# A change to a kernel

A Trainium2 kernel in raw Bass for eight cores. Each change is traced through the code before it is run; then its result is given, and at the end why.

## The inputs

From the reference program:

~~~python
kernel_name = 'mk_recurrent_d1_jaxref_4096_84cf19'
def setup_inputs(seed: int = 0):
    np.random.seed(seed)
    _w = jnp.asarray
    def _L0_attn_setup():
        import math
        import jax, jax.numpy as jnp
        import numpy as np
        NUM_HEADS = 32
        HIDDEN = 4096
        HEAD_DIM = HIDDEN // NUM_HEADS
        NEG_INF = -1e+30
        def _alibi_slopes(n: int) -> jnp.ndarray:
            cp2 = 2 ** math.floor(math.log2(n))
            base = 2.0 ** (-2.0 ** (-(math.log2(cp2) - 3)))
            slopes = base ** np.arange(1, cp2 + 1, dtype=np.float64)
            if cp2 != n:
                extra_base = 2.0 ** (-2.0 ** (-(math.log2(2 * cp2) - 3)))
                rem = min(cp2, n - cp2)
                extra = extra_base ** np.arange(1, 1 + 2 * rem, 2, dtype=np.float64)
                slopes = np.concatenate([slopes, extra])
            return jnp.asarray(slopes, dtype=jnp.float32)
        key = jax.random.key(seed)
        k1, k2, k3 = jax.random.split(key, 3)
        B, S = (2, 2048)
        hidden_states = jax.random.normal(k1, (B, S, HIDDEN), dtype=jnp.float32)
        Wqkv = jax.random.normal(k2, (HIDDEN, NUM_HEADS * HEAD_DIM + 2 * HEAD_DIM), dtype=jnp.float32) * 0.02
        Wo = jax.random.normal(k3, (HIDDEN, HIDDEN), dtype=jnp.float32) * 0.02
        return {'hidden_states': hidden_states, 'Wqkv': Wqkv, 'Wo': Wo}
    _L0_attn_in = _L0_attn_setup()
    def _L0_ffn_setup():
        import jax, jax.numpy as jnp
        import numpy as np
        HIDDEN = 4096
        INTER = 11008
        SPARSITY = 0.5
        def _ternary_weight(key, out_dim, in_dim, sparsity):
            k_mask, k_sign = jax.random.split(key)
            nonzero = jax.random.bernoulli(k_mask, 1.0 - sparsity, (out_dim, in_dim))
            sign = jnp.where(jax.random.bernoulli(k_sign, 0.5, (out_dim, in_dim)), 1.0, -1.0)
            return (nonzero * sign).astype(jnp.float32)
        key = jax.random.key(seed)
        kx, kg, ku, kd, ksg, ksu, ksd = jax.random.split(key, 7)
        x = jax.random.normal(kx, (4, 2048, HIDDEN), dtype=jnp.float32)
        Wg = _ternary_weight(kg, INTER, HIDDEN, SPARSITY)
        Wu = _ternary_weight(ku, INTER, HIDDEN, SPARSITY)
        Wd = _ternary_weight(kd, HIDDEN, INTER, SPARSITY)
        ag = jax.random.uniform(ksg, (INTER,), dtype=jnp.float32, minval=0.5, maxval=1.5) / np.sqrt(HIDDEN)
        au = jax.random.uniform(ksu, (INTER,), dtype=jnp.float32, minval=0.5, maxval=1.5) / np.sqrt(HIDDEN)
        ad = jax.random.uniform(ksd, (HIDDEN,), dtype=jnp.float32, minval=0.5, maxval=1.5) / np.sqrt(INTER)
        return {'x': x, 'Wg': Wg, 'Wu': Wu, 'Wd': Wd, 'ag': ag, 'au': au, 'ad': ad}
    _L0_ffn_in = _L0_ffn_setup()
    _d = {
        "L0_attn_hidden_states": _L0_attn_in["hidden_states"],
        "L0_attn_Wqkv": _L0_attn_in["Wqkv"],
        "L0_attn_Wo": _L0_attn_in["Wo"],
        "L0_ffn_Wg": _L0_ffn_in["Wg"],
        "L0_ffn_Wu": _L0_ffn_in["Wu"],
        "L0_ffn_Wd": _L0_ffn_in["Wd"],
        "L0_ffn_ag": _L0_ffn_in["ag"],
        "L0_ffn_au": _L0_ffn_in["au"],
        "L0_ffn_ad": _L0_ffn_in["ad"],
    }
    _x0 = _d["L0_attn_hidden_states"]
    _d["L0_attn_hidden_states"] = jax.random.normal(jax.random.fold_in(jax.random.key(seed), 1), (2, 4096, 4096), dtype=_x0.dtype)
    del _x0
    return _d
~~~

## The kernel

This version passes the check below. Parts that the changes do not touch are left out, as marked.

~~~python
import math
from contextlib import ExitStack
import numpy as np
import concourse.bass as bass
import concourse.mybir as mybir
from concourse.bass_utils import run_bass_kernel_spmd
F32 = mybir.dt.float32
BF16 = mybir.dt.bfloat16
AF = mybir.ActivationFunctionType
ALU = mybir.AluOpType
AX = mybir.AxisListType
B, S, HID, NH, DH, INTER = 2, 4096, 4096, 32, 128, 11008
HC = HID // 128
IC = INTER // 128
NBLK = S // 128
OWN = 32
TQ = NBLK * OWN
OTH = 128 - OWN
SCALE = 1.0 / math.sqrt(DH)
EPS = 1e-5
# ... lines 21 to 27 stand in the diff
    slopes = base ** np.arange(1, cp2 + 1, dtype=np.float64)
    if cp2 != n:
        extra_base = 2.0 ** (-(2.0 ** (-(math.log2(2 * cp2) - 3))))
        rem = min(cp2, n - cp2)
        extra = extra_base ** np.arange(1, 1 + 2 * rem, 2, dtype=np.float64)
        slopes = np.concatenate([slopes, extra])
    return slopes.astype(np.float64)
SLOPES = _alibi_slopes()
NCH = (16, 32)
def width(half, c):
    return 512 - 32 * (c - 16 * half) if c >= 16 * half else 512
UOFF = ([], [])
UTOT = []
for _h in (0, 1):
    _o = 0
    for _c in range(NCH[_h]):
        UOFF[_h].append(_o)
        _o += width(_h, _c)
    UTOT.append(_o)
def cum(n):
    return 48 * (n // 2) + 16 * (n % 2)
def slot_chunk(n, t):
    if n < 0 or n >= NU:
        return None
    if n % 2 == 1:
        return t
    return t // 2 if t % 2 == 0 else None
M = {}
_c = 16512
def _put(name, nbytes):
    global _c
    M[name] = _c
    _c = (_c + nbytes + 31) // 32 * 32
_put("ones_bf", 256); _put("I_bf", 256); _put("idf", 512)
_put("ag_t", 344); _put("au_t", 344); _put("ad_t", 128)
_put("kpos", 128); _put("skp", 256); _put("mask", 128)
_put("bst", 384); _put("mv", 16); _put("varp", 8); _put("lcol", 8); _put("rstd", 8)
_put("mx", 16); _put("mhi", 8); _put("mlo", 8)
assert _c <= 19840, _c
M["xn"] = 19840
M["ktsb"] = 85376
M["vk"] = 93568
M["u0"] = 101760
M["u1"] = 119168
# ... lines 72 to 81 stand in the diff
M["xntok"] = 134528
M["vT"] = 150912
M["wkv"] = 159104
M["xcv"] = 175488
assert M["xcv"] + 49152 <= 229344
M["atT"] = 101760
M["wo"] = 167296
M["sst"] = 183680
M["hA"] = 19840
M["hB"] = 191872
M["hC"] = 101760
M["wd"] = 159104
M["gE"] = 181632
M["sE"] = 183680
M["xE"] = 187776
assert M["xE"] + 4096 <= 191872 and M["hB"] + 18 * 2048 <= 229344
WDP = ((0, 22), (22, 44), (44, 65), (65, 86))
# ... lines 99 to 106 stand in the diff
        if i + 1 < 32:
            ev.append(("ln", i + 1))
        ev.append(("nm", i))
        for g in range(8):
            ev.append(("tr", i, g))
        if i in (3, 7):
            ev.append(("kv", i // 4))
        if i >= 8 and (i - 8) % 3 == 2:
# ... lines 115 to 129 stand in the diff
    def din(name, shape):
        return nc.dram_tensor(name, shape, F32, kind="ExternalInput").ap()
    x_own = din("x_own", [TQ, HID])
    x_oth = din("x_oth", [S - TQ, HID])
    x_ownT = din("x_ownT", [HC, 128, TQ])
    wq4 = din("wq4", [NH, 128, HC, 128])
    wkv4 = din("wkv4", [2, 128, HC, 128])
    wg4 = din("wg4", [IC, 128, HC, 128])
    wu4 = din("wu4", [IC, 128, HC, 128])
    wd4 = din("wd4", [HC, 128, IC, 128])
    wo4 = din("wo4", [HC, 128, NH, 128])
    agd = din("agd", [128, IC])
    aud = din("aud", [128, IC])
    addv = din("addv", [128, HC])
    kposd = din("kposd", [128, NBLK])
    maskd = din("maskd", [128, OWN])
    ident = din("ident", [128, 128])
    outT = nc.dram_tensor("outT", [HC, 128, TQ], F32, kind="ExternalOutput").ap()
    h_d = nc.dram_tensor("h_d", [IC, 128, TQ], BF16, kind="Internal").ap()
    at_d = nc.dram_tensor("at_d", [NH, 128, TQ], BF16, kind="Internal").ap()
    s_d = nc.dram_tensor("s_d", [HC, 128, TQ], F32, kind="Internal").ap()
    def sb(name, shape, dt, at=None, off=0):
        return nc.alloc_sbuf_tensor_at(name, shape, dt, offset=M[at or name] + off).ap()
# ... lines 153 to 155 left out
    ag_t = sb("ag_t", [128, IC], F32)
    au_t = sb("au_t", [128, IC], F32)
    ad_t = sb("ad_t", [128, HC], F32)
    kpos = sb("kpos", [128, NBLK], F32)
    skp = sb("skp", [128, 2, NBLK], F32)
    mask = sb("mask", [128, OWN], F32)
    bst = sb("bst", [128, 2, 48], F32)
    mv = sb("mv", [128, 2, 2], F32)
    varp = sb("varp", [128, 2, 1], F32)
    lcol = sb("lcol", [128, 2, 1], F32)
    rstd = sb("rstd", [128, 2, 1], F32)
    mx = sb("mx", [128, 4], F32)
    mhi = sb("mhi", [128, 4], BF16)
    mlo = sb("mlo", [128, 4], BF16)
    xn = sb("xn", [128, HC, TQ], BF16)
    ktsb = sb("ktsb", [128, S], BF16)
    vk = sb("vk", [128, NBLK, 128], BF16)
    ub = [sb("u0", [128, UTOT[0]], F32), sb("u1", [128, UTOT[1]], F32)]
    pb = [sb("p0", [128, 2 * UTOT[0]], BF16, at="u0"),
          sb("p1", [128, 2 * UTOT[1]], BF16, at="u1")]
# ... lines 176 to 185 stand in the diff
    xntok = sb("xntok", [128, 2, HID], BF16)
    vT = sb("vT", [128, S], BF16)
    wkv = sb("wkv", [128, 2, HC, 128], BF16)
    xcv = [sb(f"xcv{i}", [128, HC, 384], BF16, at="xcv", off=i * 24576) for i in (0, 1)]
    atT = sb("atT", [128, NH, TQ], BF16)
    wo = sb("wo", [128, 2, HC, 128], BF16)
    sst = sb("sst", [128, 2, TQ], F32)
    hreg = {"hA": (sb("hA", [128, 40, TQ], BF16), 0),
            "hB": (sb("hB", [128, 18, TQ], BF16), 40),
            "hC": (sb("hC", [128, 28, TQ], BF16), 58)}
    wd = sb("wd", [128, 4, 22, 128], BF16)
    gE = sb("gE", [128, 512], F32)
    sE = sb("sE", [128, 2, 512], F32)
    xE = sb("xE", [128, 2, 512], F32)
    def hview(ic, half):
        reg = "hA" if ic < 40 else "hB" if ic < 58 else "hC"
        t, o = hreg[reg]
        return t[:, ic - o, 512 * half:512 * half + 512]
    ktv = ktsb.rearrange("d (j r) -> d j r", r=128)
    vTv = vT.rearrange("d (j r) -> d j r", r=128)
    P = nc.alloc_psum_tensor("P", [128, 8, 512], F32).ap()
    est = ExitStack()
    SM = {}
# ... lines 209 to 217 stand in the diff
    names += [f"hl{j}" for j in range(len(HLOADS))]
    for s_ in names:
        SM[s_] = est.enter_context(nc.semaphore("s_" + s_))
    sched = schedule()
    with nc.Block() as block:
        @block.sync
        def _(q):
            consts = ((idf, ident), (ag_t, agd), (au_t, aud), (ad_t, addv), (kpos, kposd),
                      (mask, maskd))
            for j, (dst, src) in enumerate(consts):
                q.dma_start(dst[:], src[:, :]).then_inc(SM[f"c{j}"], 16)
            for i in range(32):
                if i >= 2:
                    q.wait_ge(SM["xn"], i - 1)
# ... lines 232 to 255 stand in the diff
                            h_d[lo:hi, :, :].rearrange("c p t -> p c t")
                            ).then_inc(SM[f"hl{j}"], 16)
            for oc in range(HC):
                q.wait_ge(SM["oa"], oc + 1)
                q.wait_ge(SM["ob"], oc + 1)
                q.dma_start(s_d[oc, :, :], sst[:, oc % 2, :]).then_inc(SM[f"sd{oc % 2}"], 16)
            for j, (reg, lo, hi) in enumerate(HLOADS):
                if j >= 6:
                    t, o = hreg[reg]
                    q.dma_start(t[:, lo - o:hi - o, :],
                                h_d[lo:hi, :, :].rearrange("c p t -> p c t")
                                ).then_inc(SM[f"hl{j}"], 16)
            q.wait_ge(SM["sd0"], 16 * 16)
            q.wait_ge(SM["sd1"], 16 * 16)
            for e in range(2 * HC + 2):
                if e >= 2:
                    oc, half = (e - 2) // 2, e % 2
                    q.wait_ge(SM["o"], e - 1)
                    q.dma_start(outT[oc, :, 512 * half:512 * half + 512], xE[:, half, :]
                                ).then_inc(SM[f"out{half}"], 16)
                if e < 2 * HC:
                    oc, half = e // 2, e % 2
                    q.dma_start(sE[:, half, :], s_d[oc, :, 512 * half:512 * half + 512]
                                ).then_inc(SM[f"sl{half}"], 16)
                    if e >= 2:
                        q.wait_ge(SM[f"out{half}"], 16 * oc)
                    q.dma_start(xE[:, half, :], x_ownT[oc, :, 512 * half:512 * half + 512]
                                ).then_inc(SM[f"xl{half}"], 16)
            q.wait_ge(SM["out0"], 16 * HC)
            q.wait_ge(SM["out1"], 16 * HC)
        @block.gpsimd
        def _(g):
            g.dma_start(I_bf[:], ident[:, :]).then_inc(SM["c6"], 16)
            for f in range(2):
# ... lines 290 to 311 stand in the diff
                        g.wait_ge(SM["dm"], 4 * (oc - 1) + pc + 1)
                    g.dma_start(wd[:, pc, 0:hi - lo, :], wd4[oc, :, lo:hi, :]
                                ).then_inc(SM[f"wd{pc}"], 16)
        @block.tensor
        def _(t):
            t.wait_ge(SM["c6"], 16)
            t.wait_ge(SM["c0"], 16)
            t.wait_ge(SM["ones"], 1)
            def tr(i, g):
                k = 8 * i + g
                t.wait_ge(SM["xn"], i + 1)
                if k >= 2:
                    t.wait_ge(SM["trev"], k - 1)
                for c in range(4):
                    cc = 4 * g + c
                    ins = t.matmul(P[:, S_BK[k % 2], c * 128:(c + 1) * 128],
                                   xntok[:, i % 2, cc * 128:(cc + 1) * 128], I_bf[:],
                                   start=True, stop=True)
                ins.then_inc(SM["trp"], 1)
            def kv(x):
# ... lines 332 to 335 left out
                for f in range(2):
                    for cc in range(HC):
                        if x < 2:
                            out = P[:, (PV_BK, RS_BK)[f], :]
                            rhs = xn[:, cc, 512 * x:512 * x + 512]
                        else:
                            out = P[:, (PV_BK, RS_BK)[f], 0:384]
                            rhs = xcv[x % 2][:, cc, :]
                        ins = t.matmul(out, wkv[:, f, cc, :], rhs,
                                       start=(cc == 0), stop=(cc == HC - 1))
                    ins.then_inc(SM["kv"], 1)
            def vt(q):
                t.wait_ge(SM["kve"], 20)
                if q >= 2:
                    t.wait_ge(SM["vte"], q - 1)
                else:
                    t.wait_ge(SM["trev"], 256)
                for c in range(4):
                    j = 4 * q + c
# ... lines 355 to 377 stand in the diff
                        t.wait_ge(SM["mxr"], n)
                elif c == 1 and n >= 1:
                    t.wait_ge(SM["mbe"], n)
                if k >= 2:
                    t.wait_ge(SM["u"], k - 1)
                t.matmul(P[:, S_BK[k % 2], 0:N], ktsb[:, c * 128:(c + 1) * 128],
                         qt[:, h % 2, 512 * half + 512 - N:512 * half + 512],
                         start=True, stop=True).then_inc(SM["s"], 1)
            def weigh(n, c):
                half = n % 2
                k = cum(n) + c
                N = width(half, c)
                first, last_c = c == 0, c == NCH[half] - 1
                t.wait_ge(SM["p"], k + 1)
                if first and n >= 1:
                    t.wait_ge(SM["at"], n)
                pr = pb[half][:, 2 * UOFF[half][c]:2 * UOFF[half][c] + N]
                t.matmul(P[:, PV_BK, 512 - N:512], vk[:, c, :], pr, start=first, stop=last_c)
                t.matmul(P[:, RS_BK, 512 - N:512], ones_bf[:], pr, start=first, stop=last_c
                         ).then_inc(SM["pv"], 1)
            def top(n):
                t.wait_ge(SM["acc"], n + 1)
                t.wait_ge(SM["u"], cum(n + 1))
                for b in range(4):
                    ins = t.transpose(P[:, S_BK[0], b * 128:(b + 1) * 128],
                                      acc[:, n % 2, b * 128:(b + 1) * 128], idf[:])
                ins.then_inc(SM["tm"], 1)
            def spread(n):
                t.wait_ge(SM["mx"], n + 1)
                for b in range(4):
                    o = P[:, S_BK[1], b * 128:(b + 1) * 128]
                    t.matmul(o, mhi[:, b:b + 1].to_broadcast([128, 128]), I_bf[:],
                             start=True, stop=False)
                    ins = t.matmul(o, mlo[:, b:b + 1].to_broadcast([128, 128]), I_bf[:],
                                   start=False, stop=True)
                ins.then_inc(SM["mbp"], 1)
            def pair(n, s_):
                c = slot_chunk(n, s_)
                if c is not None:
                    score(n, c)
                if n >= 1 and s_ >= LAG:
# ... lines 419 to 451 stand in the diff
                elif ev[0] == "kv":
# ... lines 453 to 479 stand in the diff
            for oc in range(HC):
                if oc >= 4:
                    t.wait_ge(SM["gE"], 2 * oc - 6)
                for pc, (lo, hi) in enumerate(WDP):
                    t.wait_ge(SM[f"wd{pc}"], 16 * (oc + 1))
                    for ic in range(lo, hi):
                        if oc == 0 and ic in first_ic:
                            t.wait_ge(SM[f"hl{first_ic[ic]}"], 16)
                        for half in range(2):
                            ins = t.matmul(P[:, 2 * (oc % 4) + half, :], wd[:, pc, ic - lo, :],
                                           hview(ic, half), start=(ic == 0), stop=(ic == IC - 1))
                            if ic == IC - 1 and half == 0:
                                ins.then_inc(SM["ea"], 1)
                    ins.then_inc(SM["dm"], 1)
        @block.vector
        def _(v):
            v.memset(ones_bf[:], 1.0).then_inc(SM["ones"], 1)
# ... lines 497 to 500 left out
            def ln(i):
                v.wait_ge(SM[f"x{i % 2}"], 16 * (i // 2 + 1))
                for j in range(8):
                    ins = v.bn_stats(bst[:, i % 2, j * 6:(j + 1) * 6],
                                     xtile[:, i % 2, j * 512:(j + 1) * 512])
                ins.then_inc(SM["bs"], 1)
# ... lines 507 to 511 left out
            def nm(i):
# ... lines 513 to 515 left out
                v.tensor_scalar(xntok[:, i % 2, :], xtile[:, i % 2, :], mv[:, i % 2, 0:1],
                                rstd[:, i % 2, 0:1], ALU.subtract, ALU.mult
                                ).then_inc(SM["xn"], 1)
            def head_bias(h):
                v.tensor_scalar(skp[:, h % 2, :], kpos[:], float(SLOPES[h]), None, ALU.mult
                                ).then_inc(SM["skp"], 1)
            def shift(n, c):
                half = n % 2
                N = width(half, c)
                o = UOFF[half][c]
                if c == 0:
                    v.wait_ge(SM["mbe"], n + 1)
                    v.wait_ge(SM["ac"], cum(n + 1))
                v.tensor_tensor(ub[half][:, o:o + N], ub[half][:, o:o + N],
                                mb[:, n % 2, 512 - N:512], ALU.subtract).then_inc(SM["w"], 1)
            def greatest(n, c):
                half = n % 2
                N = width(half, c)
                o = UOFF[half][c]
                v.wait_ge(SM["u"], cum(n) + c + 1)
                if c >= 16 * half:
                    v.tensor_tensor(ub[half][:, o:o + OWN], ub[half][:, o:o + OWN], mask[:],
                                    ALU.add).then_inc(SM["mk"], 1)
                    nmk[0] += 1
                    v.wait_ge(SM["mk"], nmk[0])
                if c == 0:
                    if n >= 2:
                        v.wait_ge(SM["tm"], n - 1)
                    ins = v.tensor_copy(acc[:, n % 2, :], ub[half][:, o:o + N])
                else:
                    v.wait_ge(SM["ac"], nac[0])
                    ins = v.tensor_tensor(acc[:, n % 2, 512 - N:512],
                                          acc[:, n % 2, 512 - N:512], ub[half][:, o:o + N],
                                          ALU.max)
                ins.then_inc(SM["ac"], 1)
                nac[0] += 1
                if c == NCH[half] - 1:
                    v.wait_ge(SM["ac"], nac[0])
                    v.nop().then_inc(SM["acc"], 1)
            def pair(n, s_):
                if n < NU and s_ == 0 and n % 2 == 0 and n // 2 + 1 < NH:
                    head_bias(n // 2 + 1)
                if n >= 1:
                    c = slot_chunk(n - 1, s_)
                    if c is not None:
                        shift(n - 1, c)
# ... lines 562 to 595 stand in the diff
            for ev in sched:
                if ev[0] == "ln":
                    ln(ev[1])
                elif ev[0] == "nm":
# ... lines 600 to 611 stand in the diff
                              ).then_inc(SM["ob"], 1)
            for e in range(2 * HC):
                oc, half = e // 2, e % 2
                v.wait_ge(SM["gE"], e + 1)
                v.wait_ge(SM[f"sl{half}"], 16 * (oc + 1))
                v.tensor_tensor(sE[:, half, :], gE[:], sE[:, half, :], ALU.mult
                                ).then_inc(SM["gs"], 1)
                v.wait_ge(SM["gs"], e + 1)
                v.wait_ge(SM[f"xl{half}"], 16 * (oc + 1))
                v.tensor_tensor(xE[:, half, :], xE[:, half, :], sE[:, half, :], ALU.add
                                ).then_inc(SM["o"], 1)
        @block.scalar
        def _(s):
            s.wait_ge(SM["c1"], 16)
            s.wait_ge(SM["c3"], 16)
            def ln(i):
                s.wait_ge(SM["stat"], i + 1)
                s.activation(lcol[:, i % 2, :], varp[:, i % 2, :], AF.Ln).then_inc(SM["ln"], 1)
                s.wait_ge(SM["ln"], i + 1)
                if i >= 2:
                    s.wait_ge(SM["xn"], i - 1)
                s.activation(rstd[:, i % 2, :], lcol[:, i % 2, :], AF.Exp, scale=-0.5
                             ).then_inc(SM["rstd"], 1)
            def tr(i, g):
                k = 8 * i + g
                s.wait_ge(SM["trp"], k + 1)
                if i < 8:
                    dst = xn[:, 4 * g:4 * g + 4, i * 128:(i + 1) * 128]
# ... lines 640 to 643 left out
                    dst = xcv[x % 2][:, 4 * g:4 * g + 4, j * 128:(j + 1) * 128]
                s.activation(dst, P[:, S_BK[k % 2], :].rearrange("p (c t) -> p c t", t=128),
                             AF.Copy).then_inc(SM["trev"], 1)
            def kv(x):
                for f, dst in ((0, ktv), (1, vTv)):
                    s.wait_ge(SM["kv"], 2 * x + f + 1)
                    bk = (PV_BK, RS_BK)[f]
                    if x < 2:
                        d = dst[:, 16 * x:16 * x + 16, 0:OWN]
                        src = P[:, bk, :].rearrange("d (j r) -> d j r", r=OWN)
                    else:
                        d = dst[:, 4 * (x - 2):4 * (x - 2) + 4, OWN:128]
                        src = P[:, bk, 0:384].rearrange("d (j r) -> d j r", r=OTH)
                    s.activation(d, src, AF.Copy).then_inc(SM["kve"], 1)
            def vt(q):
                s.wait_ge(SM["vtp"], q + 1)
# ... lines 660 to 668 stand in the diff
                k = cum(n) + c
                N = width(half, c)
                o = UOFF[half][c]
# ... lines 672 to 679 stand in the diff
                half = n % 2
                N = width(half, c)
                o = UOFF[half][c]
                s.wait_ge(SM["w"], cum(n) + c + 1)
                s.activation(pb[half][:, 2 * o:2 * o + N], ub[half][:, o:o + N], AF.Exp
                             ).then_inc(SM["p"], 1)
            def pair(n, s_):
                c = slot_chunk(n, s_)
                if c is not None:
                    biased(n, c)
                if n >= 1:
# ... lines 691 to 710 stand in the diff
                    ln(ev[1])
                elif ev[0] == "tr":
                    tr(ev[1], ev[2])
                elif ev[0] == "kv":
# ... lines 715 to 730 stand in the diff
                             ).then_inc(SM["oa"], 1)
            for e in range(2 * HC):
                oc, half = e // 2, e % 2
                if half == 0:
                    s.wait_ge(SM["ea"], oc + 1)
                else:
                    s.wait_ge(SM["dm"], 4 * oc + 4)
                if e >= 1:
                    s.wait_ge(SM["gs"], e)
                else:
                    s.wait_ge(SM["sd0"], 16 * 16)
                    s.wait_ge(SM["sd1"], 16 * 16)
                s.activation(gE[:], P[:, 2 * (oc % 4) + half, :], AF.Silu,
                             scale=ad_t[:, oc:oc + 1]).then_inc(SM["gE"], 1)
    est.close()
    return nc
# ... lines 747 to 752 left out
def _stage(inputs):
# ... lines 754 to 761 left out
    shared = {
        "wq4": lay(Wqkv[:, :HID].reshape(HC, 128, NH, 128).transpose(2, 1, 0, 3)),
        "wkv4": lay(Wqkv[:, HID:].reshape(HC, 128, 2, 128).transpose(2, 1, 0, 3)),
        "wg4": lay(Wg.reshape(IC, 128, HC, 128).transpose(0, 3, 2, 1)),
        "wu4": lay(Wu.reshape(IC, 128, HC, 128).transpose(0, 3, 2, 1)),
        "wd4": lay(Wd.reshape(HC, 128, IC, 128).transpose(0, 3, 2, 1)),
        "wo4": lay(Wo.reshape(NH, 128, HC, 128).transpose(2, 1, 0, 3)),
        "agd": lay(np.asarray(inputs["L0_ffn_ag"]).reshape(IC, 128).T),
        "aud": lay(np.asarray(inputs["L0_ffn_au"]).reshape(IC, 128).T),
# ... lines 771 to 774 left out
    for c in range(8):
# ... lines 776 to 779 left out
        in_maps.append({
# ... lines 781 to 800 left out
~~~

## The check

Each version is built for the chip and then run in the instruction-level simulator with its race detector on. The run must end, and the outputs must be finite and agree with the reference within bounds. A version can fail by a data race, a semaphore race, a deadlock, NaN or inf, wrong values, a read of memory that it has not written, or a refusal by the build. The simulator fills memory that was never written with NaN and refuses most reads of bytes that still belong to an earlier tile.

## Change 1, to the kernel above

~~~diff
--- before.py
+++ after.py
@@ -21,7 +21,9 @@
 NEG = -1e30
 NU = 2 * NH
 SLOTS = 32
-LAG = 2
+LAG = 4
+RING = 4
+TAIL = 5
 def _alibi_slopes(n=NH):
     cp2 = 2 ** math.floor(math.log2(n))
     base = 2.0 ** (-(2.0 ** (-(math.log2(cp2) - 3))))
@@ -72,10 +74,9 @@
 M["acc"] = 169344
 M["mb"] = 173440
 M["qt"] = 177536
-M["wq"] = 181632
-M["rz"] = 189824
-M["at"] = 191872
-M["wring"] = 193920
+M["rz"] = 181632
+M["at"] = 183680
+M["wring"] = 185728
 M["sgs"] = 218496
 M["hst"] = 222592
 M["xtile"] = 101760
@@ -99,8 +100,18 @@
 HLOADS = [("hA", 0, 10), ("hA", 10, 20), ("hA", 20, 30), ("hA", 30, 40),
           ("hB", 40, 49), ("hB", 49, 58),
           ("hC", 58, 67), ("hC", 67, 76), ("hC", 76, 86)]
-S_BK = (3, 4)
-PV_BK, RS_BK, Q_BK = 5, 6, 7
+S_BK = (4, 5)
+PV_BK, RS_BK = 6, 7
+def main_items():
+    ffn = [(kind, ic) for ic in range(IC) for kind in ("g", "u")]
+    items, done = [("q", 0)], 0
+    for h in range(1, NH):
+        upto = int((h - 0.5) * (len(ffn) - TAIL) / NH) // 2 * 2
+        items += ffn[done:upto] + [("q", h)]
+        done = upto
+    return items + ffn[done:]
+ITEMS = main_items()
+NPAIR = 32 * len(ITEMS)
 def schedule():
     ev = [("ln", 0)]
     for i in range(32):
@@ -115,15 +126,45 @@
             ev.append(("kv", 2 + (i - 8) // 3))
     for q in range(8):
         ev.append(("vt", q))
-    ev.append(("q0", 0))
-    ev.append(("q0", 1))
+    pos, released = 0, 0
+    def main(upto):
+        nonlocal pos
+        if upto > pos:
+            ev.append(("m", pos, upto))
+            pos = upto
+    def release():
+        nonlocal released
+        while released < pos // 32:
+            ev.append(("rel", released))
+            released += 1
+    main(32)
+    release()
+    bound = 12
+    total = NPAIR - 32 - 32 * TAIL
     for n in range(NU + 1):
+        base = 32 + total * n // (NU + 1)
+        share = 32 + total * (n + 1) // (NU + 1) - base - bound
+        load = []
+        for t in range(SLOTS):
+            w = 300
+            for m in (n - 1, n):
+                c = slot_chunk(m, t)
+                w += 0 if c is None else width(m % 2, c)
+            load.append(w)
+        acc = 0
         for t in range(SLOTS):
             ev.append(("pair", n, t))
-        ev.append(("bd", n))
-    for ic in range(IC):
-        for k in range(4):
-            ev.append(("ffn", ic, k))
+            release()
+            acc += load[t]
+            main(base + share * acc // sum(load))
+        main(base + share + 8)
+        ev.append(("top", n))
+        release()
+        main(base + share + bound)
+        ev.append(("spread", n))
+    while pos < NPAIR:
+        main(min(NPAIR, (pos // 32 + 1) * 32))
+        release()
     return ev
 def build_nc():
     nc = bass.Bass("TRN2", target_bir_lowering=False)
@@ -176,10 +217,9 @@
     acc = sb("acc", [128, 2, 512], F32)
     mb = sb("mb", [128, 2, 512], F32)
     qt = sb("qt", [128, 2, TQ], BF16)
-    wq = sb("wq", [128, HC, 128], BF16)
     rz = sb("rz", [128, 512], F32)
     at = sb("at", [128, 2, 512], BF16)
-    wring = sb("wring", [128, 3, HC, 128], BF16)
+    wring = sb("wring", [128, RING, HC, 128], BF16)
     sgs = sb("sgs", [128, 2, 512], F32)
     hst = sb("hst", [128, 2, TQ], BF16)
     xtile = sb("xtile", [128, 2, HID], F32)
@@ -209,9 +249,9 @@
     names = ["c0", "c1", "c2", "c3", "c4", "c5", "c6", "c7", "ones",
              "x0", "x1", "bs", "mvs", "stat", "ln", "rstd", "xn", "trp", "trev", "wkv", "kv",
              "kve", "vtp", "vte",
-             "wq", "qmm", "qt", "skp", "s", "u", "mk", "ac", "acc", "tm", "mxr", "mh", "mx",
+             "qt", "skp", "s", "u", "mk", "ac", "acc", "tm", "mxr", "mh", "mx",
              "mbp", "mbe", "w", "p", "pv", "rz", "at", "atd0", "atd1",
-             "w0", "w1", "w2", "fm", "sil", "h", "hd0", "hd1",
+             "w0", "w1", "w2", "w3", "fm", "sil", "h", "hd0", "hd1",
              "atl", "wo0", "wo1", "om", "oa", "ob", "sd0", "sd1",
              "wd0", "wd1", "wd2", "wd3", "ea", "dm", "gE", "gs", "o", "sl0", "sl1",
              "xl0", "xl1", "out0", "out1"]
@@ -232,24 +272,29 @@
                 src = (x_own[i * 128:(i + 1) * 128, :] if i < 8
                        else x_oth[(i - 8) * 128:(i - 7) * 128, :])
                 q.dma_start(xtile[:, i % 2, :], src).then_inc(SM[f"x{i % 2}"], 16)
-            for n in range(NU):
-                h, half = n // 2, n % 2
-                q.wait_ge(SM["at"], n + 1)
-                q.dma_start(at_d[h, :, 512 * half:512 * half + 512], at[:, n % 2, :]
-                            ).then_inc(SM[f"atd{n % 2}"], 16)
-            for ic in range(IC):
-                q.wait_ge(SM["h"], 2 * ic + 2)
+            def at_store(m):
+                q.wait_ge(SM["at"], m + 1)
+                q.dma_start(at_d[m // 2, :, 512 * (m % 2):512 * (m % 2) + 512], at[:, m % 2, :]
+                            ).then_inc(SM[f"atd{m % 2}"], 16)
+                if m == NU - 1:
+                    q.wait_ge(SM["atd0"], 16 * NH)
+                    q.wait_ge(SM["atd1"], 16 * NH)
+                    q.wait_ge(SM["pv"], cum(NU))
+                    for j in range(8):
+                        q.dma_start(atT[:, 4 * j:4 * j + 4, :],
+                                    at_d[4 * j:4 * j + 4, :, :].rearrange("h d t -> d h t")
+                                    ).then_inc(SM["atl"], 16)
+            def h_store(ic):
+                q.wait_ge(SM["h"], ic + 1)
                 q.dma_start(h_d[ic, :, :], hst[:, ic % 2, :]).then_inc(SM[f"hd{ic % 2}"], 16)
-            q.wait_ge(SM["atd0"], 16 * NH)
-            q.wait_ge(SM["atd1"], 16 * NH)
-            q.wait_ge(SM["pv"], cum(NU))
-            for j in range(8):
-                q.dma_start(atT[:, 4 * j:4 * j + 4, :],
-                            at_d[4 * j:4 * j + 4, :, :].rearrange("h d t -> d h t")
-                            ).then_inc(SM["atl"], 16)
+            for ev in sched:
+                if ev[0] == "spread" and ev[1] >= 1:
+                    at_store(ev[1] - 1)
+                elif ev[0] == "rel" and ITEMS[ev[1]][0] == "u":
+                    h_store(ITEMS[ev[1]][1])
             q.wait_ge(SM["hd0"], 16 * 43)
             q.wait_ge(SM["hd1"], 16 * 43)
-            q.wait_ge(SM["fm"], 4 * IC)
+            q.wait_ge(SM["fm"], len(ITEMS))
             for j, (reg, lo, hi) in enumerate(HLOADS[:6]):
                 t, o = hreg[reg]
                 q.dma_start(t[:, lo - o:hi - o, :],
@@ -290,22 +335,18 @@
                 g.dma_start(wkv[:, f, :, :], wkv4[f, :, :, :]).then_inc(SM["wkv"], 16)
             g.wait_ge(SM["vte"], 8)
             g.wait_ge(SM["kv"], 20)
-            for h in range(NH):
-                if h >= 1:
-                    g.wait_ge(SM["qmm"], 2 * h)
-                g.dma_start(wq[:, :, :], wq4[h, :, :, :]).then_inc(SM["wq"], 16)
-            for L in range(2 * IC):
-                if L >= 3:
-                    g.wait_ge(SM["fm"], 2 * L - 4)
-                src = (wg4 if L % 2 == 0 else wu4)[L // 2, :, :, :]
-                g.dma_start(wring[:, L % 3, :, :], src).then_inc(SM[f"w{L % 3}"], 16)
+            for k, (kind, idx) in enumerate(ITEMS):
+                if k >= RING:
+                    g.wait_ge(SM["fm"], k - RING + 1)
+                src = {"q": wq4, "g": wg4, "u": wu4}[kind][idx, :, :, :]
+                g.dma_start(wring[:, k % RING, :, :], src).then_inc(SM[f"w{k % RING}"], 16)
             g.wait_ge(SM["at"], NU)
             for oc in range(HC):
                 if oc >= 2:
-                    g.wait_ge(SM["om"], 2 * oc - 2)
+                    g.wait_ge(SM["om"], oc - 1)
                 g.dma_start(wo[:, oc % 2, :, :], wo4[oc, :, :, :]
                             ).then_inc(SM[f"wo{oc % 2}"], 16)
-            g.wait_ge(SM["om"], 2 * HC)
+            g.wait_ge(SM["om"], HC)
             for oc in range(HC):
                 for pc, (lo, hi) in enumerate(WDP):
                     if oc >= 1:
@@ -355,23 +396,27 @@
                     ins = t.matmul(P[:, S_BK[q % 2], c * 128:(c + 1) * 128],
                                    vT[:, j * 128:(j + 1) * 128], I_bf[:], start=True, stop=True)
                 ins.then_inc(SM["vtp"], 1)
-            def qproj(h, half, lo, hi):
-                if lo == 0:
-                    t.wait_ge(SM["wq"], 16 * (h + 1))
-                    if 2 * h + half >= 1:
-                        t.wait_ge(SM["qt"], 2 * h + half)
-                for cc in range(lo, hi):
-                    ins = t.matmul(P[:, Q_BK, :], wq[:, cc, :],
-                                   xn[:, cc, 512 * half:512 * half + 512],
-                                   start=(cc == 0), stop=(cc == HC - 1))
-                if hi == HC:
-                    ins.then_inc(SM["qmm"], 1)
+            def main(lo, hi):
+                for p in range(lo, hi):
+                    k, cc = p // 32, p % 32
+                    st = 2 * (k % 2)
+                    if cc == 0:
+                        t.wait_ge(SM[f"w{k % RING}"], 16 * (k // RING + 1))
+                        if k >= 2:
+                            kind, idx = ITEMS[k - 2]
+                            t.wait_ge(SM[{"q": "qt", "g": "sil", "u": "h"}[kind]], idx + 1)
+                    for half in range(2):
+                        ins = t.matmul(P[:, st + half, :], wring[:, k % RING, cc, :],
+                                       xn[:, cc, 512 * half:512 * half + 512],
+                                       start=(cc == 0), stop=(cc == HC - 1))
+                    if cc == HC - 1:
+                        ins.then_inc(SM["fm"], 1)
             def score(n, c):
                 h, half = n // 2, n % 2
                 k = cum(n) + c
                 N = width(half, c)
                 if c == 0:
-                    t.wait_ge(SM["qt"], n + 1)
+                    t.wait_ge(SM["qt"], h + 1)
                     if n == 0:
                         t.wait_ge(SM["vte"], 8)
                     else:
@@ -419,33 +464,11 @@
                     c = slot_chunk(n - 1, s_ - LAG)
                     if c is not None:
                         weigh(n - 1, c)
-                if n < NU and n // 2 + 1 < NH:
-                    if n % 2 == 0 and s_ >= 16:
-                        qproj(n // 2 + 1, 0, 2 * (s_ - 16), 2 * (s_ - 16) + 2)
-                    if n % 2 == 1 and s_ < 16:
-                        qproj(n // 2 + 1, 1, 2 * s_, 2 * s_ + 2)
-            def bd(n):
-                if n < NU:
-                    top(n)
-                if n >= 1:
-                    for s_ in range(SLOTS - LAG, SLOTS):
-                        c = slot_chunk(n - 1, s_)
-                        if c is not None:
-                            weigh(n - 1, c)
-                if n < NU:
-                    spread(n)
-            def ffn(ic, k):
-                q = 4 * ic + k
-                half, L = k % 2, 2 * ic + k // 2
-                t.wait_ge(SM[f"w{L % 3}"], 16 * (L // 3 + 1))
-                if q >= 3:
-                    pic, pk = (q - 3) // 4, (q - 3) % 4
-                    t.wait_ge(SM["sil" if pk < 2 else "h"], 2 * pic + pk % 2 + 1)
-                for cc in range(HC):
-                    ins = t.matmul(P[:, q % 3, :], wring[:, L % 3, cc, :],
-                                   xn[:, cc, 512 * half:512 * half + 512],
-                                   start=(cc == 0), stop=(cc == HC - 1))
-                ins.then_inc(SM["fm"], 1)
+            def flush(n):
+                for s_ in range(SLOTS - LAG, SLOTS):
+                    c = slot_chunk(n, s_)
+                    if c is not None:
+                        weigh(n, c)
             for ev in sched:
                 if ev[0] == "tr":
                     tr(ev[1], ev[2])
@@ -453,27 +476,31 @@
                     kv(ev[1])
                 elif ev[0] == "vt":
                     vt(ev[1])
-                elif ev[0] == "q0":
-                    qproj(0, ev[1], 0, HC)
+                elif ev[0] == "m":
+                    main(ev[1], ev[2])
                 elif ev[0] == "pair":
                     pair(ev[1], ev[2])
-                elif ev[0] == "bd":
-                    bd(ev[1])
-                elif ev[0] == "ffn":
-                    ffn(ev[1], ev[2])
+                elif ev[0] == "top":
+                    if ev[1] < NU:
+                        top(ev[1])
+                    if ev[1] >= 1:
+                        flush(ev[1] - 1)
+                elif ev[0] == "spread" and ev[1] < NU:
+                    spread(ev[1])
             t.wait_ge(SM["atl"], 16 * 8)
-            t.wait_ge(SM["h"], 2 * IC)
-            t.wait_ge(SM["sil"], 2 * IC)
+            t.wait_ge(SM["h"], IC)
+            t.wait_ge(SM["sil"], IC)
             for oc in range(HC):
                 t.wait_ge(SM[f"wo{oc % 2}"], 16 * (oc // 2 + 1))
-                for half in range(2):
-                    if oc >= 4:
-                        t.wait_ge(SM["oa" if half == 0 else "ob"], oc - 3)
-                    for cc in range(NH):
+                if oc >= 4:
+                    t.wait_ge(SM["oa"], oc - 3)
+                    t.wait_ge(SM["ob"], oc - 3)
+                for cc in range(NH):
+                    for half in range(2):
                         ins = t.matmul(P[:, (2 * oc + half) % 8, :], wo[:, oc % 2, cc, :],
                                        atT[:, cc, 512 * half:512 * half + 512],
                                        start=(cc == 0), stop=(cc == NH - 1))
-                    ins.then_inc(SM["om"], 1)
+                ins.then_inc(SM["om"], 1)
             t.wait_ge(SM["oa"], HC)
             t.wait_ge(SM["ob"], HC)
             first_ic = {lo: j for j, (_, lo, _) in enumerate(HLOADS)}
@@ -562,34 +589,33 @@
                 c = slot_chunk(n, s_)
                 if c is not None:
                     greatest(n, c)
-            def bd(n):
-                if n < NU:
-                    v.wait_ge(SM["tm"], n + 1)
-                    if n >= 1:
-                        v.wait_ge(SM["mbp"], n)
-                    v.tensor_reduce(mx[:], P[:, S_BK[0], :].rearrange("p (b k) -> p b k", k=128),
-                                    AX.X, ALU.max).then_inc(SM["mxr"], 1)
-                    v.wait_ge(SM["mxr"], n + 1)
-                    v.tensor_copy(mhi[:], mx[:]).then_inc(SM["mh"], 1)
-                    v.wait_ge(SM["mh"], n + 1)
-                    v.tensor_tensor(mlo[:], mx[:], mhi[:], ALU.subtract).then_inc(SM["mx"], 1)
+            def top(n):
+                v.wait_ge(SM["tm"], n + 1)
                 if n >= 1:
-                    m = n - 1
-                    v.wait_ge(SM["pv"], cum(n))
-                    v.reciprocal(rz[:], P[:, RS_BK, :]).then_inc(SM["rz"], 1)
-                    v.wait_ge(SM["rz"], n)
-                    if m >= 2:
-                        v.wait_ge(SM[f"atd{m % 2}"], 16 * (m // 2))
-                    v.tensor_tensor(at[:, m % 2, :], P[:, PV_BK, :], rz[:], ALU.mult
-                                    ).then_inc(SM["at"], 1)
-            def ffn(ic, half):
-                v.wait_ge(SM["fm"], 4 * ic + 3 + half)
-                v.wait_ge(SM["sil"], 2 * ic + half + 1)
-                if ic >= 2 and half == 0:
+                    v.wait_ge(SM["mbp"], n)
+                v.tensor_reduce(mx[:], P[:, S_BK[0], :].rearrange("p (b k) -> p b k", k=128),
+                                AX.X, ALU.max).then_inc(SM["mxr"], 1)
+                v.wait_ge(SM["mxr"], n + 1)
+                v.tensor_copy(mhi[:], mx[:]).then_inc(SM["mh"], 1)
+                v.wait_ge(SM["mh"], n + 1)
+                v.tensor_tensor(mlo[:], mx[:], mhi[:], ALU.subtract).then_inc(SM["mx"], 1)
+            def norm(m):
+                v.wait_ge(SM["pv"], cum(m + 1))
+                v.reciprocal(rz[:], P[:, RS_BK, :]).then_inc(SM["rz"], 1)
+                v.wait_ge(SM["rz"], m + 1)
+                if m >= 2:
+                    v.wait_ge(SM[f"atd{m % 2}"], 16 * (m // 2))
+                v.tensor_tensor(at[:, m % 2, :], P[:, PV_BK, :], rz[:], ALU.mult
+                                ).then_inc(SM["at"], 1)
+            def ffn(k, ic):
+                st = 2 * (k % 2)
+                v.wait_ge(SM["fm"], k + 1)
+                v.wait_ge(SM["sil"], ic + 1)
+                if ic >= 2:
                     v.wait_ge(SM[f"hd{ic % 2}"], 16 * (ic // 2))
-                v.scalar_tensor_tensor(hst[:, ic % 2, 512 * half:512 * half + 512],
-                                       P[:, (4 * ic + 2 + half) % 3, :], au_t[:, ic:ic + 1],
-                                       sgs[:, half, :], ALU.mult, ALU.mult
+                v.scalar_tensor_tensor(hst[:, ic % 2, :].rearrange("p (b k) -> p b k", k=512),
+                                       P[:, st:st + 2, :], au_t[:, ic:ic + 1],
+                                       sgs[:, :, :], ALU.mult, ALU.mult
                                        ).then_inc(SM["h"], 1)
             v.wait_ge(SM["c2"], 16)
             head_bias(0)
@@ -600,12 +626,15 @@
                     nm(ev[1])
                 elif ev[0] == "pair":
                     pair(ev[1], ev[2])
-                elif ev[0] == "bd":
-                    bd(ev[1])
-                elif ev[0] == "ffn" and ev[2] >= 2:
-                    ffn(ev[1], ev[2] - 2)
+                elif ev[0] == "top":
+                    if ev[1] < NU:
+                        top(ev[1])
+                    if ev[1] >= 1:
+                        norm(ev[1] - 1)
+                elif ev[0] == "rel" and ITEMS[ev[1]][0] == "u":
+                    ffn(ev[1], ITEMS[ev[1]][1])
             for oc in range(HC):
-                v.wait_ge(SM["om"], 2 * oc + 2)
+                v.wait_ge(SM["om"], oc + 1)
                 if oc >= 2:
                     v.wait_ge(SM[f"sd{oc % 2}"], 16 * (oc // 2))
                 v.tensor_copy(sst[:, oc % 2, 512:1024], P[:, (2 * oc + 1) % 8, :]
@@ -660,9 +689,12 @@
                 s.activation(vk[:, 4 * q:4 * q + 4, :],
                              P[:, S_BK[q % 2], :].rearrange("p (c d) -> p c d", d=128),
                              AF.Copy).then_inc(SM["vte"], 1)
-            def qt_out(h, half):
-                s.wait_ge(SM["qmm"], 2 * h + half + 1)
-                s.activation(qt[:, h % 2, 512 * half:512 * half + 512], P[:, Q_BK, :], AF.Copy,
+            def qt_out(k, h):
+                s.wait_ge(SM["fm"], k + 1)
+                if h >= 2:
+                    s.wait_ge(SM["s"], 48 * (h - 1))
+                s.activation(qt[:, h % 2, :].rearrange("p (b k) -> p b k", k=512),
+                             P[:, 2 * (k % 2):2 * (k % 2) + 2, :], AF.Copy,
                              scale=SCALE).then_inc(SM["qt"], 1)
             def biased(n, c):
                 h, half = n // 2, n % 2
@@ -672,8 +704,8 @@
                 s.wait_ge(SM["s"], k + 1)
                 if c == 0:
                     s.wait_ge(SM["skp"], h + 1)
-                    if n >= 2:
-                        s.wait_ge(SM["pv"], cum(n - 1))
+                if n >= 2:
+                    s.wait_ge(SM["pv"], cum(n - 2) + c + 1)
                 s.activation(ub[half][:, o:o + N], P[:, S_BK[k % 2], 0:N], AF.Identity,
                              bias=skp[:, h % 2, c:c + 1]).then_inc(SM["u"], 1)
             def expo(n, c):
@@ -691,20 +723,15 @@
                     c = slot_chunk(n - 1, s_)
                     if c is not None:
                         expo(n - 1, c)
-                if n % 2 == 1 and n < NU and n // 2 + 1 < NH and s_ == 17:
-                    qt_out(n // 2 + 1, 1)
-            def bd(n):
-                if n % 2 == 0 and n < NU and n // 2 + 1 < NH:
-                    qt_out(n // 2 + 1, 0)
-                if n < NU:
-                    s.wait_ge(SM["mbp"], n + 1)
-                    s.activation(mb[:, n % 2, :], P[:, S_BK[1], :], AF.Copy
-                                 ).then_inc(SM["mbe"], 1)
-            def ffn(ic, half):
-                s.wait_ge(SM["fm"], 4 * ic + half + 1)
+            def spread(n):
+                s.wait_ge(SM["mbp"], n + 1)
+                s.activation(mb[:, n % 2, :], P[:, S_BK[1], :], AF.Copy).then_inc(SM["mbe"], 1)
+            def ffn(k, ic):
+                st = 2 * (k % 2)
+                s.wait_ge(SM["fm"], k + 1)
                 if ic >= 1:
-                    s.wait_ge(SM["h"], 2 * ic + half - 1)
-                s.activation(sgs[:, half, :], P[:, (4 * ic + half) % 3, :], AF.Silu,
+                    s.wait_ge(SM["h"], ic)
+                s.activation(sgs[:, :, :], P[:, st:st + 2, :], AF.Silu,
                              scale=ag_t[:, ic:ic + 1]).then_inc(SM["sil"], 1)
             for ev in sched:
                 if ev[0] == "ln":
@@ -715,16 +742,16 @@
                     kv(ev[1])
                 elif ev[0] == "vt":
                     vt(ev[1])
-                elif ev[0] == "q0":
-                    qt_out(0, ev[1])
                 elif ev[0] == "pair":
                     pair(ev[1], ev[2])
-                elif ev[0] == "bd":
-                    bd(ev[1])
-                elif ev[0] == "ffn" and ev[2] < 2:
-                    ffn(ev[1], ev[2])
+                elif ev[0] == "spread" and ev[1] < NU:
+                    spread(ev[1])
+                elif ev[0] == "rel" and ITEMS[ev[1]][0] == "q":
+                    qt_out(ev[1], ITEMS[ev[1]][1])
+                elif ev[0] == "rel" and ITEMS[ev[1]][0] == "g":
+                    ffn(ev[1], ITEMS[ev[1]][1])
             for oc in range(HC):
-                s.wait_ge(SM["om"], 2 * oc + 1)
+                s.wait_ge(SM["om"], oc + 1)
                 if oc >= 2:
                     s.wait_ge(SM[f"sd{oc % 2}"], 16 * (oc // 2))
                 s.activation(sst[:, oc % 2, 0:512], P[:, (2 * oc) % 8, :], AF.Copy
~~~

### Trace

1. The diff, hunk by hunk.
 - LAG becomes 4; RING=4 and TAIL=5 are new.
 - The SBUF map drops `wq`, moves `rz`, `at` and `wring`, and gives `wring` four slots.
 - Banks: S_BK=(4,5), PV_BK=6, RS_BK=7. Projections use 0..3.
 - `main_items()` merges the Q, gate and up projections into ITEMS; `schedule()` emits "m", "rel", "top" and "spread" events.
 - Semaphores `wq` and `qmm` go and `w3` comes; `qt`, `sil`, `h`, `fm` and `om` are counted once per item or chunk.
 - The sync queue takes at and h stores from the schedule; gpsimd loads one weight ring.
 - PE gets `main`, `flush`, a new `pair`, and a halves-inside output projection.
 - DVE gets `top`, `norm` and a two-bank `ffn`; ACT gets a two-bank `qt_out` and `ffn`, and a per-chunk `pv` wait in `biased`.

2. Space. `qt` ends at 177536+4096=181632; `rz` ends at 183680; `at` ends at 185728. `wring` is 4*8192=32768, ending at 218496, which is `sgs`; `hst` ends at 226688, below 229344. `wring` overlies `xcv`, and gpsimd waits `vte` 8 and `kv` 20 before the first load, so the space closes.

3. Ring. The load of item k waits `fm` >= k-3, which means item k-4 is done in that slot. PE waits `w{k%4}` >= 16*(k//4+1). For k=4 these are fm>=1 and w0>=32. One load at a time per semaphore is in flight, since the next one waits on `fm` behind it.

4. PSUM of the items. Item k uses banks 2*(k%2) and the next one. At cc==0, k>=2, PE waits `qt`, `sil` or `h` >= idx+1 of item k-2, the last reader of those banks. The two halves open in separate banks, so neither start flag clears the other's bits. DVE's `scalar_tensor_tensor` has one PSUM tensor input, and `sgs` is SBUF, which the Trainium skill's PSUM page allows (at most one tensor input from PSUM).

5. Does `biased` still protect the overlaid p buffer? `pb` chunk c lies inside the bytes of `ub` chunk c (bytes 4*o to 4*o+2N). `s.wait_ge(SM["pv"], cum(n - 2) + c + 1)` waits for the weigh of that very chunk in n-2. Closed.

6. Does `qt_out` overwrite a live qt slot? It waits `s` >= 48*(h-1) = cum(2(h-1)), so every score of head h-2 is done. `sgs` waits `h` >= ic and `hst` waits `hd`. Those close too.

7. Is each wait met by an event that is earlier in every engine's order? All engines walk the same list. PE's `score(n,0)` now waits `qt` >= h+1, and ACT raises it only at ("rel", k) of item ("q",h). That event has to stand before ("pair", 2h, 0), because ACT's `biased(2h,0)` waits for that score. The spacing needs numbers.

8. Sizes: len(ffn)=172, len(ITEMS)=204, NPAIR=6528, total=6528-32-160=6336. At the start of n, pos = 32 + 6336*n//65. In a pass, "pair" is appended first, then `release()`, then `main`. At the end come main(base+share+8), "top", `release()`, main(base+share+12) and "spread". So the last release before pair(n+1,0) is made with pos four short of the next base.

9. First trips. q0 is item 0: main(32) then release(), before any pair. For h=1: upto=int(0.5*167/32)=2, item 3, done at 128; the base of n=2 is 32+194=226. Released in time.

10. Middle trip, h=17: upto=int(16.5*167/32)=86, item 86+17=103, done at 3328; base of n=34 is 32+3314=3346, and 3346-4=3342 covers it. h=19: upto 96, item 115, done at 3712; base of n=38 is 3736. h=21: upto 106, item 127, done at 4096; base of n=42 is 4126. All fine, but the margin narrows: FFN items per head grow at 5.22 against the 5.09 that the pace allows.

11. h=22: 21.5*167/32=112.2, so upto=112 and the item is 112+22=134, done at pos 135*32=4320. Base of n=44: 6336*44=278784, //65=4288, so 4320. At the end of n=43, main reaches 4316, "top" follows, and `release()` sees 4316//32=134, so it emits only up to rel 133. Then main(4320) finishes item 134, then comes ("spread",43), then ("pair",44,0), and only after that `release()` appends ("rel",134).

12. On the machine: PE finishes item 134 and `fm` reaches 135. Then `score(44,0)` runs `t.wait_ge(SM["qt"], h + 1)` with 23, while `qt` is 22. ACT is in `pair(44,0)`, at `s.wait_ge(SM["s"], k + 1)` in `biased(44,0)`, ahead of `qt_out(134,22)` in its own program. `s` cannot rise until PE issues that score. Neither moves.

13. Could another path raise `qt` or `s`? Only `qt_out` increments `qt` and only `score` increments `s`. DVE blocks in `greatest(44,0)` on `u`. No other engine breaks the cycle. Later heads are worse: h=27 is item 165, done at 5312, against base 5295 at n=54, so PE would not even have issued the end of the projection.

14. The tail, briefly. atT waits `atd0`, `atd1` and `pv` cum(NU); `wo` over `acc`, `mb`, `qt` and `rz` waits `at` NU; `sst` over `at` and `wring` comes after `om`, itself behind `atl`, `h` and `sil`. `om` once per chunk with `oa` and `ob` both waited fits the eight banks. PE's `top` waits `u` cum(n+1), and `spread` waits `mx`; no unordered access appears there.

15. Weighing. No race, illegal operand or unwritten read was found in the places traced before n=44. The cycle between PE's wait on `qt` 23 and ACT's wait on `s` is fixed by program order and does not depend on timing. The forecast is a deadlock at head 22, before any output is stored.

Verdict before the run: it deadlocks (chance of passing: 3 in 100).

### Result

The version deadlocked.

~~~text
DeadlockException: Deadlock detected!
simulate(): machine quiescent with 5 timeline(s) still parked — deadlock:
  Core 0: PE waits for ACT, ACT waits for PE.
  Core 0: PE is stuck at I-18809 (EventSemaphore, just before kernel.py:428): s_qt (Sem124) is 22 and must be >= 23. ACT I-50904 (Activation, kernel.py:696) would add 1, but comes 8 instructions after I-50896, where ACT is stuck; 9 more instructions would add to it.
  Core 0: ACT is stuck at I-50896 (EventSemaphore, just before kernel.py:709): s_s (Sem126) is 1056 and must be >= 1057. PE I-18812 (Matmult, kernel.py:428) would add 1, but comes 3 instructions after I-18809, where PE is stuck; 479 more instructions would add to it.
  Core 0: PL is stuck at I-1184 (EventSemaphore, just before kernel.py:342): s_fm (Sem148) is 135 and must be >= 136. PE I-18906 (Matmult, kernel.py:409) would add 1, but comes 97 instructions after I-18809, where PE is stuck; 68 more instructions would add to it.
  Core 0: DVE is stuck at I-41107 (EventSemaphore, just before kernel.py:564): s_u (Sem127) is 1056 and must be >= 1057. ACT I-50899 (Activation, kernel.py:709) would add 1, but comes 3 instructions after I-50896, where ACT is stuck; 479 more instructions would add to it.
  Core 0: SP is stuck at I-360 (EventSemaphore, just before kernel.py:289): s_h (Sem150) is 56 and must be >= 57. DVE I-41185 (TensorScalarPtr, kernel.py:616) would add 1, but comes 78 instructions after I-41107, where DVE is stuck; 29 more instructions would add to it.
~~~

## Trying a fix

Steps 11 to 13 found it: PE wants `s_qt` 23, ACT wants `s_s` 1057, and ("rel", 134) follows ("pair", 44, 0). Step 13 adds head 27, so an extra release alone is not enough. The query items themselves must follow the 198 items per 65 passes.

~~~diff
--- before.py
+++ after.py
@@ -107,5 +107,5 @@
     items, done = [("q", 0)], 0
     for h in range(1, NH):
-        upto = int((h - 0.5) * (len(ffn) - TAIL) / NH) // 2 * 2
+        upto = int(2 * h * (len(ffn) + NH - 1 - TAIL) / (NU + 1) - h - 2.5) // 2 * 2
         items += ffn[done:upto] + [("q", h)]
         done = upto
~~~

Head 22 becomes item 130, done at 4192, before 4316; head 27 becomes item 161, done at 5184, before 5291. Every head keeps over 70 positions. Too early a release would make `qt_out` wait for scores not yet issued, but even after rounding each stays past the end of pass 2h-3. `upto` stays even, so gate and up stay paired. A fault hidden after pass 44 is the remaining risk. Chance of passing: 85 in 100.

The patched version passed the check.

The run confirms the new spacing in the simulator; the patched version was not run on a chip. The patch cures the order: each query release now precedes its head's first pair. It adds no wait and undoes no part of the change. It only moves query items earlier, so 18 gate and up items follow the last one instead of 14. `schedule()` could instead force the item and its release before that pair.

## Why change 1 failed

The rule comes from the code: an increment must not follow, on its own engine, a wait that depends on it. In the kernel before the change, `qt_out` stood in `bd` of an even pass and at `s_ == 17` of the odd pass, both before the next head's scores. A chip would hang too, as the two waits cannot be satisfied.

The trace in hindsight. The forecast of the trace was right. Steps 8, 11 and 12 decided it, and they hold.

Three side remarks are false. Step 7 says that all engines walk the same list, but gpsimd walks `ITEMS`; the deadlock does not turn on that. Step 10 says that the margin narrows, but its own samples widen: base less end is 18, 24 and 30 for heads 17, 19 and 21. The rounding to even makes the margin swing from head to head, and the difference in rate only lowers it over many heads. Step 10 sampled those three heads only; that the failing run reached 22 settles the heads between.

The remark on h=27 in step 13 was not run, but its 5312 against 5295 recounts. Its "Later heads are worse" is too broad: by the same count heads 27, 29 and 31 miss their base, while 23 to 26, 28 and 30 would be released in time. The passing run of the patched version leaves the closures of steps 2 to 6 and 14 uncontradicted in the simulator.

To carry over. When a change merges producers and consumers into one static event list by two separate pacing formulas, compare for every index the position where each producer's release is emitted with its first consumer's event, late indices included, since a small difference in rate may run out only there.
